# A change to a kernel

A Trainium2 kernel in raw Bass. Each change is traced through the code before it is run; then its result is given, and at the end why.

## The inputs

From the reference program:

~~~python
kernel_name = 'mk_adaln_d1_jaxref_r8_f3fc06'
~~~

The reference program's inputs, by name, type and shape:

~~~text
L0_attn_x: float32 [8, 512, 128]
L0_attn_norm_w: float32 [128]
L0_attn_W_v: float32 [128, 128]
L0_attn_W_a: float32 [2176, 128]
L0_attn_W_out: float32 [128, 128]
L0_ffn_router_weight: float32 [8, 128]
L0_ffn_router_bias: float32 [8]
L0_ffn_gate_up_proj: float32 [8, 512, 128]
L0_ffn_gate_up_proj_bias: float32 [8, 512]
L0_ffn_down_proj: float32 [8, 128, 256]
L0_ffn_down_proj_bias: float32 [8, 128]
L0_c: float32 [8, 128]
L0_wmod: float32 [128, 768]
~~~

## The kernel

This version passes the check below. Parts that the changes do not touch are left out, as marked.

~~~python
from contextlib import ExitStack
import concourse.bass as bass
from concourse import mybir
F32 = mybir.dt.float32
ALU = mybir.AluOpType
ACT = mybir.ActivationFunctionType
AX_X = mybir.AxisListType.X
P = 128
EPS = 1e-5
ALPHA = 1.702
LIMIT = 7.0
TOP_K = 4
FLOOR = 0.25
SILU_LIMIT = 11.914 / (1.0 + 2.718281828459045 ** -11.914)
class Event:
    def __init__(self, sem, per):
        self.sem, self.per = sem, per
    def at(self, c, n):
        return c * self.per + n
def is_first(c):
    return isinstance(c, int) and c == 0
def adaln_block(nc, x, norm_w, w_v, w_a, w_out, router_w, router_b, gu_w, gu_b, down_w, down_b, cond, w_mod, out):
    B, T, D = x.shape
    E, I2, _ = gu_w.shape
    I = I2 // 2
    KI = I // P
    HI = D
    M = w_a.shape[0] // D - 1
    H = D // M
    M1 = M + 1
    NG = HI * M1
    NL = NG + D
    TS = P // B
    TILES = 2
    CS = TILES * TS
    NC = T // CS
    N = TILES * P
    HALF = M // 2
    ROW = HALF * M1
    BH = B * H
    LC = 512
    KL = -(-NL // LC)
    STEP_INCS = 4
    CONSTS = 9
    x_t = x.rearrange("b (n t) d -> n b t d", t=TS)
    out_t = out.rearrange("b (n t) d -> n b t d", t=TS)
    gate_dram = nc.dram_tensor("gate_dram", [TILES, B, H * 2, TS, ROW], F32, kind="Internal").ap()
    y_dram = nc.dram_tensor("y_dram", [TILES, B, H, TS, M], F32, kind="Internal").ap()
    with ExitStack() as ctx:
        def sb(name, shape):
            return ctx.enter_context(nc.sbuf_tensor(name, shape, F32))
        def sem(name):
            return ctx.enter_context(nc.semaphore(name))
        def event(name, per):
            return Event(sem(name), per)
# ... lines 56 to 68 left out
        nws = sb("nws", [P, 1])
        wl = sb("wl", [P, NL])
# ... lines 71 to 98 left out
        vv = sb("vv", [P, TILES, HI])
        nmax = sb("nmax", [P, TILES, HI])
        ex = sb("ex", [P, TILES, NG])
        zs = sb("zs", [P, TILES, HI])
        rz = sb("rz", [P, TILES, HI])
        rv = sb("rv", [P, TILES, HI])
        gates = sb("gates", [P, CS, ROW])
        state = sb("state", [P, CS, M1])
        prod = sb("prod", [P, ROW])
        yt_tok = sb("yt_tok", [P, TILES, HI])
        yt = sb("yt", [P, N])
        r_in = sb("r_in", [P, TILES, D])
        go = sb("go", [P, TILES, D])
        xn = sb("xn", [P, TILES, D])
        st2 = sb("st2", [P, TILES, 6])
# ... lines 114 to 137 left out
        weighted = sb("weighted", [P, 2, TILES, D])
        yacc = sb("yacc", [P, TILES, D])
        gy = sb("gy", [P, TILES, D])
        res_out = sb("res_out", [P, TILES, D])
        ps = ctx.enter_context(nc.psum_tensor("ps", [P, 8, 512], F32))
        def gu_ps(e, which):
            return ps[:, 2 + 2 * (e % 2) + which, :]
        def bank_a(j):
            return ps[:, 6, j * P:(j + 1) * P]
        def dn_ps(j):
            return ps[:, 7, j * P:(j + 1) * P]
        in_c, in_wmod, in_nw, in_wa = sem("in_c"), sem("in_wmod"), sem("in_nw"), sem("in_wa")
        in_small, in_gu, in_dn = sem("in_small"), sem("in_gu"), sem("in_dn")
        consts = sem("consts")
        passed_sp, passed_pool, passed_dve = sem("passed_sp"), sem("passed_pool"), sem("passed_dve")
        c_step = sem("c_step")
        c_t, nws_ok = sem("c_t"), sem("nws_ok")
        mod_ps, mod_step = sem("mod_ps"), sem("mod_step")
        mod_ready = sem("mod_ready")
        w_ps, w_ev_act, w_ev_dve = sem("w_ps"), sem("w_ev_act"), sem("w_ev_dve")
        x_in = [event(f"x_in{j}", 16) for j in range(TILES)]
        st1_ok, mv1_ok = event("st1_ok", TILES), event("mv1_ok", TILES)
# ... lines 160 to 166 left out
        nmax_ok = event("nmax_ok", TILES * H)
        sub_ok = event("sub_ok", 2 * TILES)
        exp_ok = event("exp_ok", TILES)
        zs_ok, rz_ok, rv_ok = event("zs_ok", TILES * H), event("rz_ok", TILES), event("rv_ok", TILES)
        norm_ok = event("norm_ok", 2 * TILES)
        g_st = [event(f"g_st{j}", 16 * B) for j in range(TILES)]
        g_ld = [event(f"g_ld{j}", 32) for j in range(TILES)]
        scan = event("scan", STEP_INCS * CS)
        y_st = [event(f"y_st{j}", 16) for j in range(TILES)]
        y_ld = [event(f"y_ld{j}", 16 * B) for j in range(TILES)]
        yt_ps, yt_ok, o_ps = event("yt_ps", 1), event("yt_ok", 1), event("o_ps", 1)
        r_ld = [event(f"r_ld{j}", 16) for j in range(TILES)]
        go_ok, xn_ok = event("go_ok", TILES), event("xn_ok", 1)
        st2_ok, mv2_ok = event("st2_ok", TILES), event("mv2_ok", TILES)
        ve2_ok, rs2_ok = event("ve2_ok", 1), event("rs2_ok", 1)
# ... lines 182 to 192 left out
        sg_ok, up_ok = event("sg_ok", E), event("up_ok", E)
# ... lines 194 to 200 left out
        DEPTH = 7
        def whole(eng, run):
            def peeled(it):
                run(*[it - d if 0 <= it - d < NC else None for d in range(DEPTH)])
            for it in range(DEPTH):
                peeled(it)
            with eng.Fori(DEPTH, NC) as it:
                run(*[it - d for d in range(DEPTH)])
            for it in range(NC, NC + DEPTH - 1):
                peeled(it)
        WA_GROUPS = [(1, 4), (5, 4), (9, 4), (13, 4)]
        N_WA = 1 + len(WA_GROUPS)
        N_GROUPS = N_WA + E + E * KI // 4 + 1
        def wl_dst(j0, n, half):
            if half == 0 or j0 == 0:
                to = j0
            else:
                to = (j0 - 1 + HALF) % M + 1
            v = wl[:, 0:NG].rearrange("p (h g i j) -> p j h g i", h=H, g=2, i=HALF)
            return v[:, to:to + n, :, half, :]
        def wl_src(bank, n, half):
            v = ps[:, bank, 0:n * P].rearrange("p (j h g i) -> p j h g i", j=n, h=H, g=2)
            return v[:, :, :, half, :]
        @block.sync
        def _(sp):
            sp.dma_start(c_rows[:, :], cond).then_inc(in_c, 16)
            sp.dma_start(wmod_sb[:, :], w_mod).then_inc(in_wmod, 16)
            sp.dma_start(nw[:, :], norm_w.rearrange("(d o) -> d o", o=1)).then_inc(in_nw, 16)
            sp.dma_start(wa_rows[:, :, :], w_a.rearrange("(r j) d -> r j d", j=M1)).then_inc(in_wa, 16)
            sp.dma_start(wv_rows[:, :], w_v).then_inc(in_small, 16)
            sp.dma_start(wo_rows[:, :], w_out).then_inc(in_small, 16)
# ... lines 232 to 235 left out
            def run(a, g, e, s, p, m, o):
# ... lines 237 to 264 left out
                if e is not None:
                    for j in range(TILES):
                        sp.wait_ge(norm_ok.sem, norm_ok.at(e, 2 * j + 2))
                        sp.sem_inc(passed_sp, 1)
                        if not is_first(e):
                            sp.wait_ge(g_ld[j].sem, g_ld[j].at(e, 0))
                            sp.sem_inc(passed_sp, 1)
                        for b in range(B):
# ... lines 273 to 275 left out
                for j in range(TILES):
                    if j == TILES - 1 and a is not None:
                        sp.wait_ge(res_ok.sem, res_ok.at(a, 1))
                        sp.sem_inc(passed_sp, 1)
                        for i in range(TILES):
                            sp.dma_start(out_t[2 * a + i], res[:, i, :]).then_inc(res_st[i].sem, 16)
                    if s is not None:
                        sp.wait_ge(scan.sem, scan.at(s, STEP_INCS * TS * (j + 1)))
                        sp.sem_inc(passed_sp, 1)
                        if not is_first(s):
                            sp.wait_ge(y_ld[j].sem, y_ld[j].at(s, 0))
                            sp.sem_inc(passed_sp, 1)
                        sp.dma_start(y_dram[j].rearrange("b h t i -> (b h) t i"),
                                     state[0:BH, j * TS:(j + 1) * TS, 1:M1]).then_inc(y_st[j].sem, 16)
                    if e is not None:
                        sp.wait_ge(g_st[j].sem, g_st[j].at(e, 16 * B))
                        sp.sem_inc(passed_sp, 1)
                        for half in range(2):
                            sp.dma_start(gates[half * BH:(half + 1) * BH, j * TS:(j + 1) * TS, :],
                                         gate_dram[j].rearrange("b (h g) t e -> g (b h) t e", g=2)[half]
                                         ).then_inc(g_ld[j].sem, 16)
                    if s is not None:
                        sp.wait_ge(y_st[j].sem, y_st[j].at(s, 16))
                        sp.sem_inc(passed_sp, 1)
                        if not is_first(s):
                            sp.wait_ge(yt_ps.sem, yt_ps.at(s - 1, 1))
                            sp.sem_inc(passed_sp, 1)
# ... lines 303 to 309 left out
        def _(pool):
            nc.gpsimd.memset(ident[:, :], 0.0).then_inc(consts, 1)
            nc.gpsimd.memset(lower[:, :, :], 1.0).then_inc(consts, 1)
            nc.gpsimd.memset(minus_half[:, :], -0.5).then_inc(consts, 1)
            nc.gpsimd.memset(eps_mean[:, :], EPS).then_inc(consts, 1)
            nc.gpsimd.memset(eps_sum[:, :], EPS * D).then_inc(consts, 1)
            nc.gpsimd.memset(state[:, :, :], 0.0).then_inc(consts, 1)
            pool.wait_ge(consts, 6)
            nc.gpsimd.memset(state[:, :, 0:1], 1.0).then_inc(consts, 1)
            nc.gpsimd.affine_select(out=ident[:, :], in_=ident[:, :], compare_op=ALU.not_equal, fill=1.0, base=0,
                                    pattern=[[-1, P]], channel_multiplier=1).then_inc(consts, 1)
            nc.gpsimd.affine_select(out=lower[:, :, :], in_=lower[:, :, :], compare_op=ALU.is_gt, fill=0.0, base=0,
                                    pattern=[[1, E], [-1, E]], channel_multiplier=0).then_inc(consts, 1)
            def both(row):
                return mod[:, row, :].unsqueeze(1).broadcast_to([P, TILES, D])
            def inv_sqrt(src, eps, mid, dst, mid_ok, dst_ok, c):
                nc.gpsimd.tensor_tensor(mid[:, :, 0], src, eps[:, :].broadcast_to([P, TILES]), ALU.add
                                        ).then_inc(mid_ok.sem, 1)
                pool.wait_ge(mid_ok.sem, mid_ok.at(c, 1))
                nc.gpsimd.tensor_tensor(dst[:, :, 0], mid[:, :, 0], minus_half[:, :].broadcast_to([P, TILES]), ALU.pow
                                        ).then_inc(dst_ok.sem, 1)
            def norm_gates(e, j, part):
                if part == 0:
                    pool.wait_ge(rv_ok.sem, rv_ok.at(e, j + 1))
                lo, hi = part * HI // 2, (part + 1) * HI // 2
                v = ex[:, j, :].rearrange("p (r k) -> p r k", k=M1)[:, lo:hi, :]
                nc.gpsimd.tensor_tensor(v[:, :, 0], v[:, :, 0], rv[:, j, lo:hi], ALU.mult)
                nc.gpsimd.tensor_tensor(v[:, :, 1:M1], v[:, :, 1:M1],
                                        rz[:, j, lo:hi].unsqueeze(2).broadcast_to([P, HI // 2, M]),
                                        ALU.mult).then_inc(norm_ok.sem, 1)
            def sub_max(g, j, part):
                lo, hi = part * HI // 2, (part + 1) * HI // 2
                pool.wait_ge(nmax_ok.sem, nmax_ok.at(g, H * j + H // 2 * (part + 1)))
                v = lg[:, j, :].rearrange("p (r k) -> p r k", k=M1)[:, lo:hi, :]
                nc.gpsimd.tensor_tensor(v, v, nmax[:, j, lo:hi].unsqueeze(2).broadcast_to([P, HI // 2, M1]),
                                        ALU.add).then_inc(sub_ok.sem, 1)
            def first_h(a):
                if is_first(a):
                    pool.wait_ge(mod_ready, 1)
                else:
                    pool.wait_ge(ht_ps.sem, ht_ps.at(a - 1, 1))
                pool.wait_ge(xh_ok.sem, xh_ok.at(a, TILES))
                nc.gpsimd.tensor_tensor(hh[:, :, :], xh[:, :, :], both(1), ALU.mult).then_inc(hm_ok.sem, 1)
                pool.wait_ge(hm_ok.sem, hm_ok.at(a, 1))
                nc.gpsimd.tensor_tensor(hh[:, :, :], hh[:, :, :], both(0), ALU.add).then_inc(h_ok.sem, 1)
            def residual(a):
                if not is_first(a):
                    for j in range(TILES):
                        pool.wait_ge(res_st[j].sem, res_st[j].at(a, 0))
                nc.gpsimd.tensor_tensor(res[:, :, :], hh[:, :, :], both(2), ALU.mult).then_inc(gh_ok.sem, 1)
                pool.wait_ge(gh_ok.sem, gh_ok.at(a, 1))
                nc.gpsimd.tensor_tensor(res[:, :, :], res[:, :, :], xg[:, :, :], ALU.add).then_inc(res_ok.sem, 1)
            def new_residual(p):
                pool.wait_ge(go_ok.sem, go_ok.at(p, TILES))
                if not is_first(p):
                    pool.wait_ge(xm_ld.sem, xm_ld.at(p, 0))
                for j in range(TILES):
                    pool.wait_ge(r_ld[j].sem, r_ld[j].at(p, 16))
                nc.gpsimd.tensor_tensor(xn[:, :, :], go[:, :, :], r_in[:, :, :], ALU.add).then_inc(xn_ok.sem, 1)
            def second_h(p):
                pool.wait_ge(xh2_ok.sem, xh2_ok.at(p, TILES))
                nc.gpsimd.tensor_tensor(h2[:, :, :], xh2[:, :, :], both(4), ALU.mult).then_inc(hm2_ok.sem, 1)
                pool.wait_ge(hm2_ok.sem, hm2_ok.at(p, 1))
                nc.gpsimd.tensor_tensor(h2[:, :, :], h2[:, :, :], both(3), ALU.add).then_inc(h2_ok.sem, 1)
            def accumulate(m, k):
                pool.wait_ge(weighted_ok.sem, weighted_ok.at(m, k + 1))
                if k == 0:
                    pool.wait_ge(bias_ok.sem, bias_ok.at(m, 1))
                else:
                    pool.wait_ge(acc_ok.sem, acc_ok.at(m, k))
                nc.gpsimd.tensor_tensor(yacc[:, :, :], yacc[:, :, :], weighted[:, k % 2, :, :], ALU.add
                                        ).then_inc(acc_ok.sem, 1)
            def run(a, g, e, s, p, m, o):
                for k in range(E):
                    if m is not None and k >= 1:
                        accumulate(m, k - 1)
                    if k == 2 and a is not None:
                        pool.wait_ge(mv1_ok.sem, mv1_ok.at(a, TILES))
                        inv_sqrt(mv1[:, :, 1], eps_mean, ve1, rs1, ve1_ok, rs1_ok, a)
                    if e is not None:
# ... lines 390 to 399 left out
                    if k == 5:
                        if p is not None:
                            pool.wait_ge(mv2_ok.sem, mv2_ok.at(p, TILES))
                            inv_sqrt(mv2[:, :, 1], eps_mean, ve2, rs2, ve2_ok, rs2_ok, p)
                        if a is not None:
                            pool.wait_ge(ms_ok.sem, ms_ok.at(a, TILES))
                            if g is not None:
                                pool.wait_ge(lg_ev.sem, lg_ev.at(g, TILES * KL))
                            inv_sqrt(ms[:, :, 0], eps_sum, me, rms, me_ok, rms_ok, a)
                        if g is not None:
# ... lines 410 to 421 left out
                if m is not None:
                    accumulate(m, E - 1)
                    pool.wait_ge(acc_ok.sem, acc_ok.at(m, E))
                    nc.gpsimd.tensor_tensor(gy[:, :, :], yacc[:, :, :], both(5), ALU.mult).then_inc(gy_ok.sem, 1)
                    if not is_first(m):
                        for j in range(TILES):
                            pool.wait_ge(out_st[j].sem, out_st[j].at(m, 0))
                    pool.wait_ge(xm_ld.sem, xm_ld.at(m, 16))
                    pool.wait_ge(gy_ok.sem, gy_ok.at(m, 1))
                    nc.gpsimd.tensor_tensor(res_out[:, :, :], gy[:, :, :], xm[:, :, :], ALU.add).then_inc(ro_ok.sem, 1)
            whole(pool, run)
        @block.scalar
        def _(act):
            act.wait_ge(in_c, 16)
            nc.scalar.activation(c_tmp[:, 0, :], c_rows[:, :], ACT.Exp, scale=-1.0).then_inc(c_step, 1)
            for k in range(6):
                act.wait_ge(mod_ps, 2)
                src = ps[:, 6 + k // 4, (k % 4) * P:(k % 4 + 1) * P]
                if k in (1, 4):
                    nc.scalar.activation(mod[:, k, :], src, ACT.Copy, bias=1.0).then_inc(mod_step, 1)
                else:
                    nc.scalar.activation(mod[:, k, :], src, ACT.Copy).then_inc(mod_step, 1)
            act.wait_ge(nws_ok, 1)
            act.wait_ge(w_ps, 1)
            for half in range(2):
                nc.scalar.activation(wl_dst(0, 1, half), wl_src(0, 1, half), ACT.Copy, scale=nws[:, 0:1])
            nc.scalar.activation(wl[:, NG:NL], ps[:, 0, P:2 * P], ACT.Copy, scale=nws[:, 0:1])
            nc.scalar.activation(wo[:, :], ps[:, 0, 2 * P:3 * P], ACT.Copy)
            nc.scalar.activation(rw[:, :], ps[:, 0, 3 * P:3 * P + E], ACT.Copy).then_inc(w_ev_act, 1)
            for n in range(1, N_GROUPS):
                if n % 2:
                    continue
                act.wait_ge(w_ps, n + 1)
                bank = n % 6
                if n < N_WA:
                    for half in range(2):
                        last = nc.scalar.activation(wl_dst(*WA_GROUPS[n - 1], half), wl_src(bank, 4, half), ACT.Copy,
                                                    scale=nws[:, 0:1])
                elif n < N_WA + E:
                    last = nc.scalar.activation(wgu[:, n - N_WA, :], ps[:, bank, :], ACT.Copy)
                elif n < N_GROUPS - 1:
                    q = n - N_WA - E
                    last = nc.scalar.activation(wd[:, 2 * q:2 * q + 2, :, :], ps[:, bank, :], ACT.Copy, scale=1.0 / ALPHA)
                else:
                    v = ps[:, bank, 0:E * 2 * KI].rearrange("p (e k) -> p e k", e=E)
# ... lines 467 to 469 left out
            def softmax_exp(e, j):
                act.wait_ge(sub_ok.sem, sub_ok.at(e, 2 * j + 2))
                if not is_first(e):
                    act.wait_ge(g_st[j].sem, g_st[j].at(e, 0))
                nc.scalar.activation(ex[:, j, :], lg[:, j, :], ACT.Exp).then_inc(exp_ok.sem, 1)
            def logits_out(g, n):
# ... lines 476 to 482 left out
                if k < KL - 1:
                    nc.scalar.activation(lg[:, j, k * LC:(k + 1) * LC], ps[:, bank, :], ACT.Copy,
                                         scale=rms[:, j, :]).then_inc(lg_ev.sem, 1)
                else:
                    w = NG - k * LC
# ... lines 488 to 490 left out
                    nc.scalar.activation(vv[:, j, :], ps[:, bank, w:w + D], ACT.Copy,
                                         scale=rms[:, j, :]).then_inc(lg_ev.sem, 1)
            def silu_and_up(m, k):
                act.wait_ge(gu_done.sem, gu_done.at(m, 2 * k + 1))
# ... lines 495 to 498 left out
                for q in range(KI):
                    last = nc.scalar.activation(sg[:, k % 2, q * N:(q + 1) * N], gu_ps(k, 0)[:, q * N:(q + 1) * N],
                                                ACT.Silu, bias=bgu[:, k, q:q + 1], scale=ALPHA)
                last.then_inc(sg_ok.sem, 1)
                act.wait_ge(gu_done.sem, gu_done.at(m, 2 * k + 2))
                for q in range(KI):
                    last = nc.scalar.activation(up[:, k % 2, q * N:(q + 1) * N], gu_ps(k, 1)[:, q * N:(q + 1) * N],
                                                ACT.Identity, bias=bgu[:, k, KI + q:KI + q + 1])
                last.then_inc(up_ok.sem, 1)
            def weigh_expert(m, k):
                act.wait_ge(dn_done.sem, dn_done.at(m, k + 1))
                act.wait_ge(weigh.sem, weigh.at(m, 5))
                if k >= 2:
                    act.wait_ge(acc_ok.sem, acc_ok.at(m, k - 1))
                elif not is_first(m):
                    act.wait_ge(acc_ok.sem, acc_ok.at(m - 1, E + k - 1))
                for j in range(TILES):
                    last = nc.scalar.activation(weighted[:, k % 2, j, :], dn_ps(j), ACT.Copy, scale=comb[:, j, k:k + 1])
                last.then_inc(weighted_ok.sem, 1)
            def run(a, g, e, s, p, m, o):
# ... lines 519 to 521 left out
                for k in range(E):
                    if m is not None:
                        silu_and_up(m, k)
                        if k == 1:
                            act.wait_ge(combt_ps.sem, combt_ps.at(m, 1))
                            nc.scalar.activation(combt[:, :], ps[0:E, 6, 0:N], ACT.Copy).then_inc(combt_ok.sem, 1)
                    if g is not None and k < KL:
                        logits_out(g, 2 * k)
                    if m is not None:
                        if k == 1:
# ... lines 532 to 534 left out
                            nc.scalar.activation(yacc[:, :, :].rearrange("p j d -> p (j d)"), ps[:, 6, 0:N],
                                                 ACT.Copy).then_inc(bias_ok.sem, 1)
                        if k >= 1:
                            weigh_expert(m, k - 1)
                    if g is not None and k < KL:
                        logits_out(g, 2 * k + 1)
                    if k == 2 and p is not None:
                        act.wait_ge(yt_ps.sem, yt_ps.at(p, 1))
                        nc.scalar.activation(yt[:, :], ps[:, 6, 0:N], ACT.Copy).then_inc(yt_ok.sem, 1)
                    if k == 3 and a is not None:
                        act.wait_ge(h_ok.sem, h_ok.at(a, 1))
# ... lines 546 to 548 left out
                    if k == 5 and a is not None:
                        act.wait_ge(ht_ps.sem, ht_ps.at(a, 1))
                        nc.scalar.activation(ht[:, :], ps[:, 6, 0:N], ACT.Copy).then_inc(ht_ok.sem, 1)
                    if k == 6 and p is not None:
                        act.wait_ge(h2t_ps.sem, h2t_ps.at(p, 1))
                        if m is not None:
                            act.wait_ge(h2t_ok.sem, h2t_ok.at(m, 1))
                        nc.scalar.activation(h2t_next[:, :], ps[:, 6, 0:N], ACT.Copy).then_inc(h2t_next_ok.sem, 1)
                if m is not None:
                    weigh_expert(m, E - 1)
# ... lines 559 to 563 left out
        def _(dve):
# ... lines 565 to 568 left out
            dve.wait_ge(c_step, 3)
            nc.vector.tensor_tensor(c_rows[:, :], c_rows[:, :], c_tmp[:, 2, :], ALU.mult).then_inc(c_step, 1)
            dve.wait_ge(c_t, 1)
            nc.vector.tensor_copy(c_tok[:, :].rearrange("p (b t) -> p b t", b=B),
                                  ps[:, 5, 0:B].unsqueeze(2).broadcast_to([P, B, TS])).then_inc(c_step, 1)
            done = 6
            for k in (2, 5):
                dve.wait_ge(mod_step, done)
                nc.vector.scalar_tensor_tensor(out=g_abs[:, :], in0=mod[:, k, :], scalar=-1.0, in1=mod[:, k, :],
                                               op0=ALU.mult, op1=ALU.max).then_inc(mod_step, 1)
                done += 1
                dve.wait_ge(mod_step, done)
                nc.vector.tensor_scalar(g_abs[:, :], g_abs[:, :], FLOOR, None, ALU.max).then_inc(mod_step, 1)
                nc.vector.tensor_scalar(mod[:, k, :], mod[:, k, :], 0.0, 2.0, ALU.is_ge, ALU.mult).then_inc(mod_step, 1)
                done += 2
                dve.wait_ge(mod_step, done)
# ... lines 585 to 591 left out
            dve.wait_ge(in_nw, 16)
            nc.vector.tensor_scalar(nws[:, :], nw[:, :], float(D) ** 0.5, None, ALU.mult).then_inc(nws_ok, 1)
            dve.wait_ge(nws_ok, 1)
            for n in range(1, N_GROUPS):
                if n % 2 == 0:
                    continue
                dve.wait_ge(w_ps, n + 1)
                bank = n % 6
                if n < N_WA:
                    for half in range(2):
                        last = nc.vector.tensor_scalar(wl_dst(*WA_GROUPS[n - 1], half), wl_src(bank, 4, half),
                                                       nws[:, 0:1], None, ALU.mult)
                elif n < N_WA + E:
                    last = nc.vector.tensor_copy(wgu[:, n - N_WA, :], ps[:, bank, :])
                elif n < N_GROUPS - 1:
                    q = n - N_WA - E
                    last = nc.vector.tensor_scalar(wd[:, 2 * q:2 * q + 2, :, :].rearrange("p e k d -> p (e k d)"),
                                                   ps[:, bank, :], 1.0 / ALPHA, None, ALU.mult)
                else:
                    v = ps[:, bank, 0:E * 2 * KI].rearrange("p (e k) -> p e k", e=E)
                    nc.vector.tensor_scalar(bgu[:, :, 0:KI], v[:, :, 0:KI], ALPHA, None, ALU.mult)
                    last = nc.vector.tensor_scalar(bgu[:, :, KI:2 * KI], v[:, :, KI:2 * KI], 1.0, None, ALU.add)
                last.then_inc(w_ev_dve, 1)
            dve.wait_ge(consts, CONSTS)
            def normalise(dst, src, mv, rs, rs_ok, dst_ok, c, j):
                dve.wait_ge(rs_ok.sem, rs_ok.at(c, 1))
                nc.vector.tensor_scalar(dst[:, j, :], src[:, j, :], mv[:, j, 0:1], rs[:, j, :],
                                        ALU.subtract, ALU.mult).then_inc(dst_ok.sem, 1)
            def row_max(g, j, h):
                done = -(-(h + 1) * M * M1 // LC)
                dve.wait_ge(lg_ev.sem, lg_ev.at(g, KL * j + done))
                nc.vector.tensor_reduce(nmax[:, j, h * M:(h + 1) * M],
                                        lg[:, j, h * M * M1:(h + 1) * M * M1].rearrange("p (r k) -> p r k", k=M1),
                                        AX_X, ALU.max, negate=True).then_inc(nmax_ok.sem, 1)
            def row_sum(e, j, h):
                if h == 0:
                    dve.wait_ge(exp_ok.sem, exp_ok.at(e, j + 1))
                nc.vector.tensor_reduce(zs[:, j, h * M:(h + 1) * M],
                                        ex[:, j, h * M * M1:(h + 1) * M * M1].rearrange("p (r k) -> p r k", k=M1),
                                        AX_X, ALU.add).then_inc(zs_ok.sem, 1)
            def row_inverse(e, j):
                dve.wait_ge(zs_ok.sem, zs_ok.at(e, H * (j + 1)))
                if not is_first(e):
                    dve.wait_ge(norm_ok.sem, norm_ok.at(e - 1, 2 * j + 2))
                nc.vector.reciprocal(rz[:, j, :], zs[:, j, :]).then_inc(rz_ok.sem, 1)
            def row_value(e, j):
                dve.wait_ge(rz_ok.sem, rz_ok.at(e, j + 1))
                nc.vector.tensor_tensor(rv[:, j, :], rz[:, j, :], vv[:, j, :], ALU.mult).then_inc(rv_ok.sem, 1)
            def scan_products(s, t):
                if t % TS == 0:
                    j = t // TS
                    dve.wait_ge(g_ld[j].sem, g_ld[j].at(s, 32))
                    if not is_first(s):
                        dve.wait_ge(y_st[j].sem, y_st[j].at(s, 0))
                if not (is_first(s) and t == 0):
                    dve.wait_ge(scan.sem, scan.at(s, STEP_INCS * t))
                nc.vector.tensor_tensor(
                    prod[:, :].rearrange("p (i k) -> p i k", k=M1),
                    gates[:, t, :].rearrange("p (i k) -> p i k", k=M1),
                    state[:, (t - 1) % CS, :].unsqueeze(1).broadcast_to([P, HALF, M1]), ALU.mult).then_inc(scan.sem, 1)
            def scan_sums(s, t):
                dve.wait_ge(scan.sem, scan.at(s, STEP_INCS * t + 1))
                nc.vector.tensor_reduce(state[:, t, 1:1 + HALF], prod[:, :].rearrange("p (i k) -> p i k", k=M1),
                                        AX_X, ALU.add).then_inc(scan.sem, 1)
            def scan_exchange(s, t):
                dve.wait_ge(scan.sem, scan.at(s, STEP_INCS * t + 2))
                nc.vector.tensor_copy(state[0:BH, t, 1 + HALF:M1], state[BH:2 * BH, t, 1:1 + HALF]).then_inc(scan.sem, 1)
                nc.vector.tensor_copy(state[BH:2 * BH, t, 1 + HALF:M1], state[0:BH, t, 1:1 + HALF]).then_inc(scan.sem, 1)
            def router_ranks(p, n):
                other = rl[:, :, :].unsqueeze(2).broadcast_to([P, TILES, E, E])
                own = rl[:, :, :].unsqueeze(3).broadcast_to([P, TILES, E, E])
                if n == 0:
                    dve.wait_ge(r_ps.sem, r_ps.at(p, 1))
                    nc.vector.tensor_tensor(rl[:, :, :],
                                            ps[:, 6, 0:N].rearrange("p (j c) -> p j c", j=TILES)[:, :, 0:E],
                                            rb[:, :].unsqueeze(1).broadcast_to([P, TILES, E]), ALU.add
                                            ).then_inc(rank_in.sem, 1)
                elif n == 1:
                    dve.wait_ge(rank_in.sem, rank_in.at(p, 1))
                    nc.vector.tensor_reduce(rmx[:, :], rl[:, :, :], AX_X, ALU.max).then_inc(rank_in.sem, 1)
                    nc.vector.tensor_tensor(req[:, :, :, :], other, own, ALU.is_equal).then_inc(rank_in.sem, 1)
                elif n == 2:
                    dve.wait_ge(rank_in.sem, rank_in.at(p, 3))
                    nc.vector.tensor_tensor(rdl[:, :, :], rl[:, :, :], rmx[:, :].unsqueeze(2).broadcast_to([P, TILES, E]),
                                            ALU.subtract).then_inc(rank_in.sem, 1)
                    nc.vector.tensor_tensor(req[:, :, :, :], req[:, :, :, :],
                                            lower[:, :, :].unsqueeze(1).broadcast_to([P, TILES, E, E]), ALU.mult
                                            ).then_inc(rank_in.sem, 1)
                elif n == 3:
                    nc.vector.tensor_tensor(rgt[:, :, :, :], other, own, ALU.is_gt).then_inc(rank_in.sem, 1)
                else:
                    dve.wait_ge(rank_in.sem, rank_in.at(p, 6))
                    nc.vector.tensor_tensor(rgt[:, :, :, :], rgt[:, :, :, :], req[:, :, :, :], ALU.add
                                            ).then_inc(rank_in.sem, 1)
            def combine_weights(m, n):
# ... lines 687 to 689 left out
                elif n == 1:
                    dve.wait_ge(weigh.sem, weigh.at(m, 1))
                    dve.wait_ge(rex_ok.sem, rex_ok.at(m, 1))
                    nc.vector.scalar_tensor_tensor(out=rsl[:, :, :].rearrange("p j e -> p (j e)"),
                                                   in0=rank[:, :, :].rearrange("p j e -> p (j e)"), scalar=TOP_K - 0.5,
                                                   in1=rex[:, :, :].rearrange("p j e -> p (j e)"), op0=ALU.is_lt,
                                                   op1=ALU.mult).then_inc(weigh.sem, 1)
                elif n == 2:
                    dve.wait_ge(weigh.sem, weigh.at(m, 2))
# ... lines 699 to 702 left out
                else:
# ... lines 704 to 706 left out
                    nc.vector.tensor_tensor(comb[:, :, :], rsl[:, :, :], rrec[:, :].unsqueeze(2).broadcast_to([P, TILES, E]),
                                            ALU.mult).then_inc(weigh.sem, 1)
            def clamp_up(m, k):
                dve.wait_ge(up_ok.sem, up_ok.at(m, k + 1))
                nc.vector.tensor_scalar(up[:, k % 2, :], up[:, k % 2, :], 1.0 + LIMIT, 1.0 - LIMIT,
                                        ALU.min, ALU.max).then_inc(clamp_ok.sem, 1)
            def hidden(m, k, q):
                if q == 0:
                    dve.wait_ge(sg_ok.sem, sg_ok.at(m, k + 1))
                    dve.wait_ge(clamp_ok.sem, clamp_ok.at(m, k + 1))
                    if k >= 2:
                        dve.wait_ge(dn_done.sem, dn_done.at(m, k - 1))
                    elif not is_first(m):
                        dve.wait_ge(dn_done.sem, dn_done.at(m - 1, E + k - 1))
                cols = slice(q * N, (q + 1) * N)
                nc.vector.scalar_tensor_tensor(out=act_t[:, k % 2, cols], in0=sg[:, k % 2, cols], scalar=SILU_LIMIT,
                                               in1=up[:, k % 2, cols], op0=ALU.min, op1=ALU.mult).then_inc(act_ok.sem, 1)
            def aggregate(st, mv, st_ok, mv_ok, c, j):
                dve.wait_ge(st_ok.sem, st_ok.at(c, j + 1))
                dve.sem_inc(passed_dve, 1)
                nc.vector.bn_aggr(mv[:, j, :], st[:, j, :]).then_inc(mv_ok.sem, 1)
            def between(k, n, a, g, e, p, m):
                if m is not None:
                    if n == 3:
                        clamp_up(m, k)
                    if n == 5:
                        hidden(m, k, 0)
                    if n == 6:
                        hidden(m, k, 1)
                if e is not None:
                    if k == 0 and n in (8, 9, 10, 11):
                        row_sum(e, 0, n - 8)
                    if k == 1 and n in (0, 1, 2, 4):
                        row_sum(e, 0, 4 + min(n, 3))
                    if k == 1 and n == 9:
                        row_inverse(e, 0)
                    if k == 1 and n == 11:
                        row_value(e, 0)
                    if k == 2 and n in (0, 1, 2, 4, 7, 8, 9, 10):
                        row_sum(e, 1, (0, 1, 2, 4, 7, 8, 9, 10).index(n))
                    if k == 3 and n == 0:
                        row_inverse(e, 1)
                    if k == 3 and n == 2:
                        row_value(e, 1)
                if g is not None:
                    if k == 3 and n in (4, 7, 8, 9):
                        row_max(g, 0, (4, 7, 8, 9).index(n))
                    if k == 4 and n in (0, 1, 2, 4):
                        row_max(g, 0, 4 + (0, 1, 2, 4).index(n))
                    if k == 5 and n in (4, 9, 10, 11):
                        row_max(g, 1, (4, 9, 10, 11).index(n))
                    if k == 6 and n in (0, 1, 2, 4):
                        row_max(g, 1, 4 + (0, 1, 2, 4).index(n))
                if a is not None:
                    if k == 1 and n in (7, 8):
                        dve.wait_ge(x_in[n - 7].sem, x_in[n - 7].at(a, 16))
                        nc.vector.bn_stats(st1[:, n - 7, :], xg[:, n - 7, :]).then_inc(st1_ok.sem, 1)
                    if k == 1 and n == 10:
                        for j in range(TILES):
                            aggregate(st1, mv1, st1_ok, mv1_ok, a, j)
                    if k == 2 and n == 11:
                        for j in range(TILES):
                            normalise(xh, xg, mv1, rs1, rs1_ok, xh_ok, a, j)
                if p is not None:
                    if k == 3 and n in (10, 11):
                        dve.wait_ge(o_ps.sem, o_ps.at(p, 1))
                        nc.vector.tensor_tensor(go[:, n - 10, :], bank_a(n - 10), mod[:, 2, :], ALU.mult
                                                ).then_inc(go_ok.sem, 1)
                    if k == 4 and n in (9, 10):
                        dve.wait_ge(xn_ok.sem, xn_ok.at(p, 1))
                        nc.vector.bn_stats(st2[:, n - 9, :], xn[:, n - 9, :]).then_inc(st2_ok.sem, 1)
                    if k == 5 and n == 0:
                        for j in range(TILES):
                            aggregate(st2, mv2, st2_ok, mv2_ok, p, j)
                    if k == 5 and n in (7, 8):
                        normalise(xh2, xn, mv2, rs2, rs2_ok, xh2_ok, p, n - 7)
                    if k == 7 and n in (4, 7, 8, 9, 10):
                        router_ranks(p, (4, 7, 8, 9, 10).index(n))
                if m is not None and k == 0 and n in (0, 1, 2, 4, 7):
                    combine_weights(m, (0, 1, 2, 4, 7).index(n))
            def run(a, g, e, s, p, m, o):
                for t in range(CS):
                    k, n = t // (CS // E), 3 * (t % (CS // E))
                    if s is not None:
                        scan_products(s, t)
                    between(k, n, a, g, e, p, m)
                    if s is not None:
                        scan_sums(s, t)
                    between(k, n + 1, a, g, e, p, m)
                    if s is not None:
                        scan_exchange(s, t)
                    between(k, n + 2, a, g, e, p, m)
                if p is not None:
                    dve.wait_ge(h2t_next_ok.sem, h2t_next_ok.at(p, 1))
                    if m is not None:
                        dve.wait_ge(gu_done.sem, gu_done.at(m, 2 * E))
                    nc.vector.tensor_copy(h2t[:, :], h2t_next[:, :]).then_inc(h2t_ok.sem, 1)
            whole(dve, run)
        @block.tensor
        def _(pe):
            pe.wait_ge(consts, CONSTS)
            pe.wait_ge(c_step, 4)
            nc.tensor.transpose(ps[:, 5, 0:B], c_rows[:, :], ident[0:B, 0:B]).then_inc(c_t, 1)
# ... lines 810 to 814 left out
            for n in range(N_GROUPS):
                bank = n % 6
                if n >= 6:
                    if n % 2 == 0:
                        pe.wait_ge(w_ev_act, (n - 6) // 2 + 1)
                    else:
                        pe.wait_ge(w_ev_dve, (n - 6) // 2 + 1)
                if n == 0:
                    pe.wait_ge(in_wa, 16)
# ... lines 824 to 848 left out
                last.then_inc(w_ps, 1)
            pe.wait_ge(w_ev_act, (N_GROUPS + 1) // 2)
            pe.wait_ge(w_ev_dve, N_GROUPS // 2)
            pe.wait_ge(mod_ready, 1)
            def logits(g, n):
                j, k = n // KL, n % KL
                if n == 0:
                    pe.wait_ge(ht_ok.sem, ht_ok.at(g, 1))
                if n >= 2:
                    pe.wait_ge(lg_ev.sem, lg_ev.at(g, n - 1))
                elif not is_first(g):
                    pe.wait_ge(lg_ev.sem, lg_ev.at(g - 1, TILES * KL + n - 1))
                w = min(LC, NL - k * LC)
                nc.tensor.matmul(ps[:, n % 2, 0:w], ht[:, j * P:(j + 1) * P], wl[:, k * LC:k * LC + w], start=True,
                                 stop=True).then_inc(lg_ps.sem, 1)
            def gate_up(m, k):
                if k == 0:
                    pe.wait_ge(h2t_ok.sem, h2t_ok.at(m, 1))
                if k >= 2:
                    pe.wait_ge(up_ok.sem, up_ok.at(m, k - 1))
                elif not is_first(m):
                    pe.wait_ge(up_ok.sem, up_ok.at(m - 1, E + k - 1))
                for which in range(2):
                    for q in range(KI):
                        last = nc.tensor.matmul(gu_ps(k, which)[:, q * N:(q + 1) * N],
                                                wgu[:, k, which * I + q * P:which * I + (q + 1) * P], h2t[:, :],
                                                start=True, stop=True)
                    last.then_inc(gu_done.sem, 1)
            def down(m, k):
                pe.wait_ge(act_ok.sem, act_ok.at(m, KI * (k + 1)))
                if k >= 1:
                    pe.wait_ge(weighted_ok.sem, weighted_ok.at(m, k))
                elif not is_first(m):
                    pe.wait_ge(weighted_ok.sem, weighted_ok.at(m - 1, E))
                for j in range(TILES):
                    for q in range(KI):
                        last = nc.tensor.matmul(dn_ps(j), act_t[:, k % 2, q * N + j * P:q * N + (j + 1) * P],
                                                wd[:, k, q, :], start=(q == 0), stop=(q == KI - 1))
                last.then_inc(dn_done.sem, 1)
# ... lines 888 to 948 left out
_INS = ['L0_attn_x', 'L0_attn_norm_w', 'L0_attn_W_v', 'L0_attn_W_a', 'L0_attn_W_out', 'L0_ffn_router_weight',
        'L0_ffn_router_bias', 'L0_ffn_gate_up_proj', 'L0_ffn_gate_up_proj_bias', 'L0_ffn_down_proj',
        'L0_ffn_down_proj_bias', 'L0_c', 'L0_wmod']
_OUTS = [((8, 512, 128), 'float32')]
def kernel(**inputs):
# ... lines 954 to 959 left out
    for name in _INS:
        a = _np.ascontiguousarray(inputs[name])
        arrays[f"in_{name}_dram"] = a
        args.append(nc.dram_tensor(f"in_{name}_dram", a.shape, _mybir.dt.from_np(a.dtype), kind="ExternalInput").ap())
    for i, (shape, dtype) in enumerate(_OUTS):
        dt = _mybir.dt.from_np(_np.dtype(dtype))
        args.append(nc.dram_tensor(f"out_{i}_dram", shape, dt, kind="ExternalOutput").ap())
# ... lines 967 to 971 left out
~~~

## The check

Each version is built for the chip and then run in the instruction-level simulator with its race detector on. The run must end, and the outputs must be finite and agree with the reference within bounds. A version can fail by a data race, a semaphore race, a deadlock, NaN or inf, wrong values, a read of memory that it has not written, or a refusal by the build. The simulator fills memory that was never written with NaN and refuses most reads of bytes that still belong to an earlier tile.

## Change 1, to the kernel above

~~~diff
--- before.py
+++ after.py
@@ -35,16 +35,15 @@
     CS = TILES * TS
     NC = T // CS
     N = TILES * P
-    HALF = M // 2
-    ROW = HALF * M1
+    ROW = M * M1
     BH = B * H
     LC = 512
     KL = -(-NL // LC)
-    STEP_INCS = 4
-    CONSTS = 9
+    STEP_INCS = 2
+    CONSTS = 7
     x_t = x.rearrange("b (n t) d -> n b t d", t=TS)
     out_t = out.rearrange("b (n t) d -> n b t d", t=TS)
-    gate_dram = nc.dram_tensor("gate_dram", [TILES, B, H * 2, TS, ROW], F32, kind="Internal").ap()
+    gate_dram = nc.dram_tensor("gate_dram", [TILES, B, H, TS, ROW], F32, kind="Internal").ap()
     y_dram = nc.dram_tensor("y_dram", [TILES, B, H, TS, M], F32, kind="Internal").ap()
     with ExitStack() as ctx:
         def sb(name, shape):
@@ -102,9 +101,9 @@
         zs = sb("zs", [P, TILES, HI])
         rz = sb("rz", [P, TILES, HI])
         rv = sb("rv", [P, TILES, HI])
-        gates = sb("gates", [P, CS, ROW])
-        state = sb("state", [P, CS, M1])
-        prod = sb("prod", [P, ROW])
+        gates = sb("gates", [BH, CS, ROW])
+        ys = sb("ys", [BH, TILES, TS, M])
+        prod = sb("prod", [BH, ROW])
         yt_tok = sb("yt_tok", [P, TILES, HI])
         yt = sb("yt", [P, N])
         r_in = sb("r_in", [P, TILES, D])
@@ -141,14 +140,15 @@
         res_out = sb("res_out", [P, TILES, D])
         ps = ctx.enter_context(nc.psum_tensor("ps", [P, 8, 512], F32))
         def gu_ps(e, which):
-            return ps[:, 2 + 2 * (e % 2) + which, :]
+            return ps[:, 2 + (2 * e + which) % 3, :]
+        state = ps[0:BH, 5, 0:TS * M1].rearrange("p (t k) -> p t k", k=M1)
         def bank_a(j):
             return ps[:, 6, j * P:(j + 1) * P]
         def dn_ps(j):
             return ps[:, 7, j * P:(j + 1) * P]
         in_c, in_wmod, in_nw, in_wa = sem("in_c"), sem("in_wmod"), sem("in_nw"), sem("in_wa")
         in_small, in_gu, in_dn = sem("in_small"), sem("in_gu"), sem("in_dn")
-        consts = sem("consts")
+        consts, state_set = sem("consts"), sem("state_set")
         passed_sp, passed_pool, passed_dve = sem("passed_sp"), sem("passed_pool"), sem("passed_dve")
         c_step = sem("c_step")
         c_t, nws_ok = sem("c_t"), sem("nws_ok")
@@ -170,8 +170,9 @@
         zs_ok, rz_ok, rv_ok = event("zs_ok", TILES * H), event("rz_ok", TILES), event("rv_ok", TILES)
         norm_ok = event("norm_ok", 2 * TILES)
         g_st = [event(f"g_st{j}", 16 * B) for j in range(TILES)]
-        g_ld = [event(f"g_ld{j}", 32) for j in range(TILES)]
+        g_ld = [event(f"g_ld{j}", 16) for j in range(TILES)]
         scan = event("scan", STEP_INCS * CS)
+        ys_ok = event("ys_ok", TILES)
         y_st = [event(f"y_st{j}", 16) for j in range(TILES)]
         y_ld = [event(f"y_ld{j}", 16 * B) for j in range(TILES)]
         yt_ps, yt_ok, o_ps = event("yt_ps", 1), event("yt_ok", 1), event("o_ps", 1)
@@ -211,16 +212,11 @@
         WA_GROUPS = [(1, 4), (5, 4), (9, 4), (13, 4)]
         N_WA = 1 + len(WA_GROUPS)
         N_GROUPS = N_WA + E + E * KI // 4 + 1
-        def wl_dst(j0, n, half):
-            if half == 0 or j0 == 0:
-                to = j0
-            else:
-                to = (j0 - 1 + HALF) % M + 1
-            v = wl[:, 0:NG].rearrange("p (h g i j) -> p j h g i", h=H, g=2, i=HALF)
-            return v[:, to:to + n, :, half, :]
-        def wl_src(bank, n, half):
-            v = ps[:, bank, 0:n * P].rearrange("p (j h g i) -> p j h g i", j=n, h=H, g=2)
-            return v[:, :, :, half, :]
+        def wl_dst(j0, n):
+            v = wl[:, 0:NG].rearrange("p (r j) -> p j r", j=M1)
+            return v[:, j0:j0 + n, :]
+        def wl_src(bank, n):
+            return ps[:, bank, 0:n * P].rearrange("p (j r) -> p j r", j=n)
         @block.sync
         def _(sp):
             sp.dma_start(c_rows[:, :], cond).then_inc(in_c, 16)
@@ -280,20 +276,18 @@
                         for i in range(TILES):
                             sp.dma_start(out_t[2 * a + i], res[:, i, :]).then_inc(res_st[i].sem, 16)
                     if s is not None:
-                        sp.wait_ge(scan.sem, scan.at(s, STEP_INCS * TS * (j + 1)))
+                        sp.wait_ge(ys_ok.sem, ys_ok.at(s, j + 1))
                         sp.sem_inc(passed_sp, 1)
                         if not is_first(s):
                             sp.wait_ge(y_ld[j].sem, y_ld[j].at(s, 0))
                             sp.sem_inc(passed_sp, 1)
                         sp.dma_start(y_dram[j].rearrange("b h t i -> (b h) t i"),
-                                     state[0:BH, j * TS:(j + 1) * TS, 1:M1]).then_inc(y_st[j].sem, 16)
+                                     ys[:, j, :, :]).then_inc(y_st[j].sem, 16)
                     if e is not None:
                         sp.wait_ge(g_st[j].sem, g_st[j].at(e, 16 * B))
                         sp.sem_inc(passed_sp, 1)
-                        for half in range(2):
-                            sp.dma_start(gates[half * BH:(half + 1) * BH, j * TS:(j + 1) * TS, :],
-                                         gate_dram[j].rearrange("b (h g) t e -> g (b h) t e", g=2)[half]
-                                         ).then_inc(g_ld[j].sem, 16)
+                        sp.dma_start(gates[:, j * TS:(j + 1) * TS, :],
+                                     gate_dram[j].rearrange("b h t e -> (b h) t e")).then_inc(g_ld[j].sem, 16)
                     if s is not None:
                         sp.wait_ge(y_st[j].sem, y_st[j].at(s, 16))
                         sp.sem_inc(passed_sp, 1)
@@ -313,9 +307,7 @@
             nc.gpsimd.memset(minus_half[:, :], -0.5).then_inc(consts, 1)
             nc.gpsimd.memset(eps_mean[:, :], EPS).then_inc(consts, 1)
             nc.gpsimd.memset(eps_sum[:, :], EPS * D).then_inc(consts, 1)
-            nc.gpsimd.memset(state[:, :, :], 0.0).then_inc(consts, 1)
-            pool.wait_ge(consts, 6)
-            nc.gpsimd.memset(state[:, :, 0:1], 1.0).then_inc(consts, 1)
+            pool.wait_ge(consts, 5)
             nc.gpsimd.affine_select(out=ident[:, :], in_=ident[:, :], compare_op=ALU.not_equal, fill=1.0, base=0,
                                     pattern=[[-1, P]], channel_multiplier=1).then_inc(consts, 1)
             nc.gpsimd.affine_select(out=lower[:, :, :], in_=lower[:, :, :], compare_op=ALU.is_gt, fill=0.0, base=0,
@@ -443,8 +435,7 @@
                     nc.scalar.activation(mod[:, k, :], src, ACT.Copy).then_inc(mod_step, 1)
             act.wait_ge(nws_ok, 1)
             act.wait_ge(w_ps, 1)
-            for half in range(2):
-                nc.scalar.activation(wl_dst(0, 1, half), wl_src(0, 1, half), ACT.Copy, scale=nws[:, 0:1])
+            nc.scalar.activation(wl_dst(0, 1), wl_src(0, 1), ACT.Copy, scale=nws[:, 0:1])
             nc.scalar.activation(wl[:, NG:NL], ps[:, 0, P:2 * P], ACT.Copy, scale=nws[:, 0:1])
             nc.scalar.activation(wo[:, :], ps[:, 0, 2 * P:3 * P], ACT.Copy)
             nc.scalar.activation(rw[:, :], ps[:, 0, 3 * P:3 * P + E], ACT.Copy).then_inc(w_ev_act, 1)
@@ -454,9 +445,8 @@
                 act.wait_ge(w_ps, n + 1)
                 bank = n % 6
                 if n < N_WA:
-                    for half in range(2):
-                        last = nc.scalar.activation(wl_dst(*WA_GROUPS[n - 1], half), wl_src(bank, 4, half), ACT.Copy,
-                                                    scale=nws[:, 0:1])
+                    last = nc.scalar.activation(wl_dst(*WA_GROUPS[n - 1]), wl_src(bank, 4), ACT.Copy,
+                                                scale=nws[:, 0:1])
                 elif n < N_WA + E:
                     last = nc.scalar.activation(wgu[:, n - N_WA, :], ps[:, bank, :], ACT.Copy)
                 elif n < N_GROUPS - 1:
@@ -598,9 +588,8 @@
                 dve.wait_ge(w_ps, n + 1)
                 bank = n % 6
                 if n < N_WA:
-                    for half in range(2):
-                        last = nc.vector.tensor_scalar(wl_dst(*WA_GROUPS[n - 1], half), wl_src(bank, 4, half),
-                                                       nws[:, 0:1], None, ALU.mult)
+                    last = nc.vector.tensor_scalar(wl_dst(*WA_GROUPS[n - 1]), wl_src(bank, 4), nws[:, 0:1], None,
+                                                   ALU.mult)
                 elif n < N_WA + E:
                     last = nc.vector.tensor_copy(wgu[:, n - N_WA, :], ps[:, bank, :])
                 elif n < N_GROUPS - 1:
@@ -613,6 +602,11 @@
                     last = nc.vector.tensor_scalar(bgu[:, :, KI:2 * KI], v[:, :, KI:2 * KI], 1.0, None, ALU.add)
                 last.then_inc(w_ev_dve, 1)
             dve.wait_ge(consts, CONSTS)
+            dve.wait_ge(w_ev_dve, N_GROUPS // 2)
+            nc.vector.memset(state, 0.0).then_inc(state_set, 1)
+            dve.wait_ge(state_set, 1)
+            nc.vector.memset(state[:, :, 0:1], 1.0).then_inc(state_set, 1)
+            dve.wait_ge(state_set, 2)
             def normalise(dst, src, mv, rs, rs_ok, dst_ok, c, j):
                 dve.wait_ge(rs_ok.sem, rs_ok.at(c, 1))
                 nc.vector.tensor_scalar(dst[:, j, :], src[:, j, :], mv[:, j, 0:1], rs[:, j, :],
@@ -640,23 +634,22 @@
             def scan_products(s, t):
                 if t % TS == 0:
                     j = t // TS
-                    dve.wait_ge(g_ld[j].sem, g_ld[j].at(s, 32))
-                    if not is_first(s):
-                        dve.wait_ge(y_st[j].sem, y_st[j].at(s, 0))
+                    dve.wait_ge(g_ld[j].sem, g_ld[j].at(s, 16))
                 if not (is_first(s) and t == 0):
                     dve.wait_ge(scan.sem, scan.at(s, STEP_INCS * t))
                 nc.vector.tensor_tensor(
                     prod[:, :].rearrange("p (i k) -> p i k", k=M1),
                     gates[:, t, :].rearrange("p (i k) -> p i k", k=M1),
-                    state[:, (t - 1) % CS, :].unsqueeze(1).broadcast_to([P, HALF, M1]), ALU.mult).then_inc(scan.sem, 1)
+                    state[:, (t - 1) % TS, :].unsqueeze(1).broadcast_to([BH, M, M1]), ALU.mult).then_inc(scan.sem, 1)
             def scan_sums(s, t):
                 dve.wait_ge(scan.sem, scan.at(s, STEP_INCS * t + 1))
-                nc.vector.tensor_reduce(state[:, t, 1:1 + HALF], prod[:, :].rearrange("p (i k) -> p i k", k=M1),
+                nc.vector.tensor_reduce(state[:, t % TS, 1:M1], prod[:, :].rearrange("p (i k) -> p i k", k=M1),
                                         AX_X, ALU.add).then_inc(scan.sem, 1)
-            def scan_exchange(s, t):
-                dve.wait_ge(scan.sem, scan.at(s, STEP_INCS * t + 2))
-                nc.vector.tensor_copy(state[0:BH, t, 1 + HALF:M1], state[BH:2 * BH, t, 1:1 + HALF]).then_inc(scan.sem, 1)
-                nc.vector.tensor_copy(state[BH:2 * BH, t, 1 + HALF:M1], state[0:BH, t, 1:1 + HALF]).then_inc(scan.sem, 1)
+            def scan_out(s, j):
+                if not is_first(s):
+                    dve.wait_ge(y_st[j].sem, y_st[j].at(s, 0))
+                dve.wait_ge(scan.sem, scan.at(s, STEP_INCS * TS * (j + 1)))
+                nc.vector.tensor_copy(ys[:, j, :, :], state[0:BH, :, 1:M1]).then_inc(ys_ok.sem, 1)
             def router_ranks(p, n):
                 other = rl[:, :, :].unsqueeze(2).broadcast_to([P, TILES, E, E])
                 own = rl[:, :, :].unsqueeze(3).broadcast_to([P, TILES, E, E])
@@ -792,9 +785,9 @@
                     between(k, n, a, g, e, p, m)
                     if s is not None:
                         scan_sums(s, t)
+                        if t % TS == TS - 1:
+                            scan_out(s, t // TS)
                     between(k, n + 1, a, g, e, p, m)
-                    if s is not None:
-                        scan_exchange(s, t)
                     between(k, n + 2, a, g, e, p, m)
                 if p is not None:
                     dve.wait_ge(h2t_next_ok.sem, h2t_next_ok.at(p, 1))
@@ -864,11 +857,14 @@
             def gate_up(m, k):
                 if k == 0:
                     pe.wait_ge(h2t_ok.sem, h2t_ok.at(m, 1))
-                if k >= 2:
-                    pe.wait_ge(up_ok.sem, up_ok.at(m, k - 1))
-                elif not is_first(m):
-                    pe.wait_ge(up_ok.sem, up_ok.at(m - 1, E + k - 1))
                 for which in range(2):
+                    if which == 0 and k >= 2:
+                        pe.wait_ge(up_ok.sem, up_ok.at(m, k - 1))
+                    elif which == 1 and k >= 1:
+                        pe.wait_ge(sg_ok.sem, sg_ok.at(m, k))
+                    elif not is_first(m):
+                        pe.wait_ge(sg_ok.sem, sg_ok.at(m - 1, E))
+                        pe.wait_ge(up_ok.sem, up_ok.at(m - 1, E))
                     for q in range(KI):
                         last = nc.tensor.matmul(gu_ps(k, which)[:, q * N:(q + 1) * N],
                                                 wgu[:, k, which * I + q * P:which * I + (q + 1) * P], h2t[:, :],
~~~

### Trace

1. The diff, hunk by hunk.
- Constants: `ROW` becomes M * M1, `STEP_INCS` 4 to 2, `CONSTS` 9 to 7, and `gate_dram` loses its factor of 2.
- Buffers: `gates` and `prod` go to BH partitions, `ys` is new, SBUF `state` goes.
- PSUM: `gu_ps` rotates over banks 2, 3, 4; `state` is a view of bank 5; semaphore `state_set` is new.
- Events: `g_ld` per 32 to 16, new `ys_ok`.
- `wl_dst`/`wl_src` lose `half`.
- SP: the y store reads `ys` after `ys_ok`; one gate load replaces two.
- Pool: two state memsets go.
- ACT and DVE weight evacuation: one instruction per group.
- DVE: memsets of `state`; scan indices modulo TS; `scan_exchange` goes, `scan_out` comes.
- DVE run: call sites.
- PE `gate_up`: waits per `which`.

2. Sizes. B=8, T=512, D=128 give TS=16, CS=32, NC=16, N=256. WA_GROUPS ends at 16, so M=16, M1=17, H=8, BH=64, HI=128, NG=2176, NL=2304, KL=5, ROW=272. The N*KI columns of one bank give KI=2, and the scan's CS // E with n up to 11 gives E=8. N_GROUPS = 5+8+4+1 = 18. `gates` grows from 17408 to 34816 bytes per partition, `prod` by 544, `ys` adds 2048, `state` frees 2176. Growth is 17824 bytes. The total cannot be formed, since many buffers are left out. The large visible ones (`wl` 9216, `ex` 17408, `gates` 34816) plus those inferred from use (`lg` 17408, `wgu` 16384, `wd` 8192) come to about 101 KiB. Staging rows and small tiles come on top, against the roughly 208 KiB usable. Overflow is not indicated.

3. `gate_dram` [2, 8, 8, 16, 272]. The load pairs `gates[:, j*TS:(j+1)*TS, :]`, shape [64,16,272], with `"b h t e -> (b h) t e"`, also [64,16,272]. It increments by 16, and both readers follow: `g_ld[j].at(s, 16)` on DVE and `g_ld[j].at(e, 0)` = 16e on SP. The store into `gate_dram` is in left-out lines. Per token it must carry 8*272 = 2176 values, equal to NG, so a split by ROW fits; the lines themselves are not guessed at.

4. Weight columns. Source `"p (j r) -> p j r"` with j=4 has r=128. Destination `"p (r j) -> p j r"` with j=17 has r=128, sliced j0:j0+4. Groups 1..4 cover j 1..16 and group 0 covers j=0, so column r*17+j is written exactly once. Row r = h*16+i holds 17 weights, constant first, as `v[:, :, 0]` with `rv` expects. The old permutation served partitions 64..127, where the other half of the state stood first; no such partitions remain. The order now agrees with state slots 1..16.

5. Constants count. Pool increments five times (ident, lower, minus_half, eps_mean, eps_sum), waits for 5, then two affine selects give 7 = CONSTS. Both visible waiters use CONSTS.

6. Can setup still touch bank 5 when `state` is set? `c_t` uses `ps[:, 5, 0:B]` early and DVE itself reads it. Groups n%6 == 5 are 5, 11, 17, all odd, so DVE evacuates them. DVE waits `w_ps` up to 18 and then `w_ev_dve` >= 9, which is all nine odd groups. No setup group follows 17. The memset of 0 is waited on before the memset of column 0 to 1.0, and `state_set` >= 2 precedes the first scan. Visible users afterwards are logits on banks 0 and 1, `gu_ps` on 2 to 4, and 6 and 7 for the rest. Bank 5 is then DVE's alone, so no collision arises from visible lines.

7. Legality in PSUM. 16*17 = 272 fp32 columns fit in 512. The Trainium skill's PSUM page allows VectorE writes of 4-byte types and at most one PSUM tensor input: `scan_products` has `gates` in SBUF and `state` in PSUM; `tensor_reduce` reads SBUF `prod` and writes PSUM; `scan_out` reads PSUM and writes SBUF. All start at partition 0. Accumulate bits do not matter, as no matmul visits these columns afterwards.

8. Scan by hand. s=0,t=0: reads slot (-1)%16 = 15, zeros with 1.0 in column 0; scan=1; sums waits 1, writes slot 0; scan=2. t=1 waits 2 and reads slot 0. At t=15 sums waits 31 and makes 32; `scan_out(0,0)` waits 2*16*1 = 32 and copies slots 0..15. t=16 waits 32, reads slot 15. t=31 ends at 64, `scan_out(0,1)` waits 64. s=1,t=0 waits 64 and reads slot 15, which t=31 wrote. Column 0 is never overwritten, since sums writes 1:M1.

9. Can `scan_sums` at t=16 overwrite slot 0 while `scan_out` still reads it? Nothing waits on `ys_ok` in DVE. Queue order is scan_out, possible between work, products(16), then sums(16) waiting for scan 33. Only products(16) supplies 33, and it stands behind `scan_out`. The Trainium skill's VectorE page says the next operation does not start until the pipe empties, and calls that no visibility fence for read-after-write. Here the hazard is a read followed by a write, with a completed later instruction and a semaphore wait between them. In a strict FIFO that completes in order, 33 implies that the copy has read its data. At t=31 the same chain runs through products of the next chunk at 65.

10. `ys` reuse: `scan_out(s,j)` waits `y_st[j].at(s, 0)` = 16s, meaning the store of s-1 has completed. SP reads after `ys_ok.at(s, j+1)` = 2s+j+1; increments come in order j=0, j=1. The dropped `y_st` wait in `scan_products` guarded the DMA's read of `state`; no DMA reads it now. Shape [64,16,16] matches `y_dram[j]` merged.

11. `gates` reuse: the load for e overwrites tile j that chunk s=e-1 read. SP first waits `ys_ok.at(s, j+1)`, and `scan_out` had waited for all increments up to step 16(j+1), products included. Closed, though more indirectly than before.

12. `gate_up` banks. Use u=2k+which goes to bank 2+u%3: k=0 gives 2,3; k=1 gives 4,2; k=2 gives 3,4; k=7 gives 4,2. Use u follows u-3. For which=0 that is `up` of k-2: wait `up_ok.at(m, k-1)`, right. For which=1 it is gate of k-1: wait `sg_ok.at(m, k)`, right. For u=0,1,2 of a later chunk, `sg_ok` and `up_ok` at (m-1, E) require every earlier read. On chunk 0 uses 0..2 meet banks already freed by `w_ev_act` and `w_ev_dve`. ACT reads through the same `gu_ps(k, ...)`.

13. Could the new sg wait close a cycle? gate_up(k) now needs sg(k-1), hence ACT through stage k-2: down(k-3), logits 2(k-2)+1, and for example `yt_ps` before gate_up(4). PE's `run` is left out, so its order is not proved. A stage-by-stage order issues these before gate_up(k). gate_up(m,0) already waits for `h2t_ok`, which DVE gives after `gu_done.at(m, 2 * E)` of the previous chunk; the ups of that chunk then depend only on work PE has already issued.

14. Weighing. No visible line fails. The riskiest new access is the overwrite of slot 0 in bank 5 after `scan_out`, closed by `dve.wait_ge(scan.sem, scan.at(s, STEP_INCS * t + 1))`, with products behind the copy in the queue. What remains is PE's hidden order under the tighter waits, the hidden gate store and the unformed space total. The forecast is a pass.

Verdict before the run: it passes the check (chance of passing: 86 in 100).

### Result

The version passed the check. It also gave the right result on a Trainium2 chip.

## Why change 1 passed

A near version failed with a data race:

~~~text
RaceCondition: Single-core race (core 0)
WRITE(ps) without proper synchronization with prior op READ(ps) which is DVE instruction #22, but this WRITE is only synchronized with DVE instructions through #19.
Prior Instruction I-2933 : DVE TensorScalarPtr wait:S[w_ps]>=18 out=[dt.float32@bgu_set:[[32, 128], [4, 8], [1, 2]]] in=[dt.float32@ps_set+2560:[[4096, 128], [4, 8], [1, 2]], 1.702] op0=AluOpType.mult reverse0=False op1=AluOpType.bypass reverse1=False apply_transpose=False is_tensor_scalar_addr=False is_scalar_tensor_tensor=False is_tensor_tensor_scan=False negate_second_output=False 
[cut]
~~~

From that version to this one:

~~~diff
--- before.py
+++ after.py
@@ -603,4 +603,5 @@
                 last.then_inc(w_ev_dve, 1)
             dve.wait_ge(consts, CONSTS)
+            dve.wait_ge(w_ev_dve, N_GROUPS // 2)
             nc.vector.memset(state, 0.0).then_inc(state_set, 1)
             dve.wait_ge(state_set, 1)
~~~

The new `state` lies in PSUM bank 5, and the last setup group uses that bank: n = 17 and 17 % 6 = 5. DVE evacuates that group with two `bgu` instructions, and only the second carries `w_ev_dve`. `dve.wait_ge(w_ev_dve, N_GROUPS // 2)` asks for 18 // 2 = 9, one per odd group. Both reads have therefore finished before `nc.vector.memset(state, 0.0)` overwrites their columns.

The near version lacks only that wait. Its message names I-2933, which waits `w_ps` >= 18 and reads `ps_set+2560`. 2560 = 5 * 512, so this is bank 5, and the factor 1.702 is the `ALPHA` multiply of the first `bgu` instruction. The writing instruction is cut off; it is likely the zero memset. The write was ordered only through DVE #19, while the read is #22. Sitting later in the same DVE queue did not count as order. The message supplies that rule for the checker. The Trainium skill's VectorE page states a kindred fact for read-after-write: DRAIN does not make it safe on the same engine.

The later overwrite of slot 0 is ordered by the `scan` increment of `scan_products`, queued behind `scan_out`. The rotating `gu_ps` banks are freed by the `up_ok` and `sg_ok` waits.

The trace in hindsight. Step 6 decided it: nine odd groups, bank 5 last used by group 17, and the wait for 9 ahead of the memset. That is the exact line whose removal raced, although step 14 ranked the slot 0 overwrite in step 9 as riskier. Step 3 left the `gate_dram` store open, step 2 had no full space total, and step 13 leaned on PE's left-out `run`. The pass and the chip result settle all three for this version: it builds, ends and gives right values. Step 9's argument from a later completed DVE instruction was accepted by the checker.

To carry over. When a buffer moves into a PSUM bank that setup also used, find the last setup reader of that bank, even on the same engine, and check that the first new write is ordered by a wait, direct or through other engines' waits, on a semaphore that this reader, or a later compute instruction or drain of its engine (not a `sem_inc` or nop with no covering wait or drain before it), increments, or, on the same engine, by an explicit drain between the two.
